# A change to a kernel

A Trainium2 kernel in raw Bass. Each change is traced through the code before it is run; then its result is given, and at the end why.

## The inputs

From the reference program:

~~~python
kernel_name = 'mk_prb_d1_jaxref_r8_336b27'
_drawn_inputs = setup_inputs
def setup_inputs(seed: int=0):
    np.random.seed(seed)
    _w = jnp.asarray
    def _L0_attn_setup():
        import jax, jax.numpy as jnp
        import numpy as np
        EPS = 1e-06
        def _rmsnorm(x, scale):
            var = jnp.mean(jnp.square(x), axis=-1, keepdims=True)
            return x * jax.lax.rsqrt(var + EPS) * scale
        key = jax.random.key(seed)
        ks = jax.random.split(key, 6)
        B, S, D, H, Dh = (2, 256, 128, 16, 64)
        x = jax.random.normal(ks[0], (B, S, D), dtype=jnp.float32)
        norm_scale = jnp.ones((D,), dtype=jnp.float32)
        wq = jax.random.normal(ks[1], (D, H, Dh), dtype=jnp.float32) / np.sqrt(D)
        wk = jax.random.normal(ks[2], (D, H, Dh), dtype=jnp.float32) / np.sqrt(D)
        wv = jax.random.normal(ks[3], (D, H, Dh), dtype=jnp.float32) / np.sqrt(D)
        w_out = jax.random.normal(ks[4], (H, Dh, D), dtype=jnp.float32) / np.sqrt(H * Dh)
        b_out = jnp.zeros((D,), dtype=jnp.float32)
        return {'x': x, 'norm_scale': norm_scale, 'wq': wq, 'wk': wk, 'wv': wv, 'w_out': w_out, 'b_out': b_out}
    _L0_attn_in = _L0_attn_setup()
    def _L0_ffn_setup():
        import jax, jax.numpy as jnp
        import numpy as np
        EMB, HID, E, TOPK = (128, 512, 8, 2)
        key = jax.random.key(seed)
        ks = jax.random.split(key, 10)
        s = 0.02
        return {'x': jax.random.normal(ks[0], (4, 256, EMB), jnp.float32), 'rw1': s * jax.random.normal(ks[1], (EMB, HID), jnp.float32), 'rb1': jnp.zeros((HID,), jnp.float32), 'rw2': s * jax.random.normal(ks[2], (HID, E), jnp.float32), 'rb2': jnp.zeros((E,), jnp.float32), 'w1': s * jax.random.normal(ks[3], (E, EMB, HID), jnp.float32), 'b1': jnp.zeros((E, HID), jnp.float32), 'w2': s * jax.random.normal(ks[4], (E, HID, EMB), jnp.float32), 'b2': jnp.zeros((E, EMB), jnp.float32)}
    _L0_ffn_in = _L0_ffn_setup()
    _d = {'L0_attn_x': _L0_attn_in['x'], 'L0_attn_norm_scale': _L0_attn_in['norm_scale'], 'L0_attn_wq': _L0_attn_in['wq'], 'L0_attn_wk': _L0_attn_in['wk'], 'L0_attn_wv': _L0_attn_in['wv'], 'L0_attn_w_out': _L0_attn_in['w_out'], 'L0_attn_b_out': _L0_attn_in['b_out'], 'L0_ffn_rw1': _L0_ffn_in['rw1'], 'L0_ffn_rb1': _L0_ffn_in['rb1'], 'L0_ffn_rw2': _L0_ffn_in['rw2'], 'L0_ffn_rb2': _L0_ffn_in['rb2'], 'L0_ffn_w1': _L0_ffn_in['w1'], 'L0_ffn_b1': _L0_ffn_in['b1'], 'L0_ffn_w2': _L0_ffn_in['w2'], 'L0_ffn_b2': _L0_ffn_in['b2']}
    _x0 = _d['L0_attn_x']
    _d['L0_attn_x'] = jax.random.normal(jax.random.fold_in(jax.random.key(seed), 1), (16, 512, 128), dtype=_x0.dtype)
    del _x0
    return _d
def setup_inputs(seed=0):
    import zlib
    import numpy as np
    out = dict(_drawn_inputs(seed))
    spreads = {'L0_attn_norm_scale': (1.0, 0.2),
     'L0_attn_b_out': (0.0, 0.1),
     'L0_ffn_rb1': (0.0, 0.277),
     'L0_ffn_rb2': (0.0, 0.1),
     'L0_ffn_b1': (0.0, 0.46),
     'L0_ffn_b2': (0.0, 0.1)}
    factors = {}
    for name, (base, spread) in spreads.items():
        noise = np.random.default_rng([zlib.crc32(name.encode()), seed]).standard_normal(out[name].shape)
        drawn = base * np.exp(spread * noise) if base else spread * noise
        out[name] = jnp.asarray(drawn.astype(out[name].dtype))
    for name, factor in factors.items():
        out[name] = (out[name] * factor).astype(out[name].dtype)
    return out
~~~

## The kernel

This version passes the check below. Parts that the changes do not touch are left out, as marked.

~~~python
from contextlib import ExitStack
import numpy as np
import concourse.bass as bass
from concourse import mybir
F32 = mybir.dt.float32
F32R = mybir.dt.float32r
I32 = mybir.dt.int32
U32 = mybir.dt.uint32
ALU = mybir.AluOpType
ACT = mybir.ActivationFunctionType
AX = mybir.AxisListType
P = 128
D = 128
S = 512
H = 16
DH = 64
HP = H // 2
QT = S // P
E = 8
HID = 512
NC = HID // P
GB = 2 * HP
BIG = 1.0e30
ROW = 132
WARM = 16
WSPLIT = 24
PE_ORDER = ["S0 S1 T0 T1 kq T2 T3 inverse ahead attend spread route experts weighted".split()] * 2
DVE_ORDER = ["max0 turn0 inverse max1 low turn1 values sums side".split()] * 2
ACT_ORDER = ["exp00 turn0 high exp01 exp10 turn1 exp11 values hi side".split()] * 2
TURN_ON = [["dve", "act"], ["dve", "act"], ["dve", "act"], ["dve", "act"]]
VALUES_ON = [["dve", "act", "dve", "act"], ["dve", "act", "dve", "act"]]
HIGH_ON = ["dve", "dve", "dve", "dve"]
PLAN = {
    -5: [("rows",)],
    -2: [("turn",), ("in",)],
    0: [("h", 0), ("halves", 0), ("h", 1), ("halves", 1), ("h", 2), ("halves", 2), ("h", 3)],
    1: [("out",)],
    3: [("y",)],
    5: [("back",), ("add", 0)],
    6: [("add", 1)],
}
OWN = {0: {-1: [("turn",)]}, -1: {2: [("y",)], 3: [("back",), ("add", 0), ("add", 1)]}}
AHEAD = {
    1: [("halves", 3)],
}
HOLD = {"S0": (0.9, 4.0), "S1": (0.7, 5.3), "T": (0.5, 1.9), "kq": (0.8, 1.8), "V": (0.8, 1.6), "PV": (3.6, 1.1), "R": (0.2, 1.1), "OP": (1.7, 1.1), "h1": (0.8, 3.1), "w2": (2.9, 1.0), "xg": (0.5, 3.9), "yT": (0.6, 3.9), "r1": (0.8, 2.8), "hT": (0.6, 2.8), "xT": (0.5, 3.4), "oT": (0.5, 1.7), "other": (0.9, 1.2)}
ORDERS = {"dve": DVE_ORDER, "act": ACT_ORDER}
class Queues:
    def __init__(self):
        self.items = {"pe": [], "dve": [], "act": [], "pool": [], "sp": []}
        self.open = {k: [] for k in self.items}
        self.count = {}
        self.value = {}
    def add(self, engine, make, needs=(), name=None, step=1, sem=None, place="side"):
        key = None
        if name is not None:
            key = sem or (engine + "_" + name[0])
            self.count.setdefault(key, 0)
        self.open[engine].append((place, make, [n for n in needs if n is not None], name, key, step))
    def close(self, odd=0):
        for engine, waiting in self.open.items():
            order = ORDERS[engine][odd] if engine in ORDERS else ["side"]
            for place, make, needs, name, key, step in sorted(waiting, key=lambda w: order.index(w[0])):
                if key is not None:
                    self.count[key] += step
                    self.value[name] = (key, self.count[key])
                self.items[engine].append((make, needs, key, step))
            waiting.clear()
    def emit(self, engine, eng, sems):
        seen = {}
        for make, needs, key, step in self.items[engine]:
            for sem, value in (self.value[n] for n in needs):
                if seen.get(sem, 0) < value:
                    eng.wait_ge(sems[sem], value)
                    seen[sem] = value
            ins = make(eng)
            if key is not None:
                ins.then_inc(sems[key], step)
def block_kernel(nc, x, wq, wk, wv, wout, ns, bout, rw1, rb1, rw2, rb2, w1, w2, bias, ident, tri, consts, out):
    T = x.shape[0]
    NB = T // S
    GROUPS = NB * GB
    PAIRS = NB * HP
    REGION = T + S
    NT = (2 * T) // S + E - 1
    EARLY = NB // 2
    FIRST = EARLY * GB + 10
    LAST = NB - 1
    q = Queues()
    add = q.add
    with ExitStack() as ctx:
        def sb(name, shape, dt=F32, to=ctx):
            return to.enter_context(nc.sbuf_tensor(name, shape, dt))
        xin = sb("xin", [P, 3, QT, D])
        idn = sb("idn", [P, P])
        TRI = sb("TRI", [P, P])
        ONES = sb("ONES", [P, P])
        CON = sb("CON", [P, 3, QT * E])
        TILES = sb("TILES", [P, NT])
        WQ = sb("WQ", [P, 2, H * DH], F32R)
        WK = sb("WK", [P, 2, H * DH], F32R)
        WV = sb("WV", [P, 2, H * DH], F32R)
        WO = sb("WO", [P, HP, D])
        RB2 = sb("RB2", [P, 1])
        RB1 = sb("RB1", [P, NC])
        RB1H = sb("RB1H", [P, NC])
        NS = sb("NS", [P, 1])
        BO = sb("BO", [P, 1])
        HALF = sb("HALF", [P, 2 * QT])
        bn = sb("bn", [P, QT, 6])
        mv = sb("mv", [P, NB, QT, 2])
        sqi = sb("sqi", [P, 2 * QT])
        sqo = sb("sqo", [P, NB, 2 * QT])
        HR = sb("HR", [P, QT, D])
        PAD = sb("PAD", [P, QT, ROW])
        TOK = sb("TOK", [P, NB * QT], I32)
        HT = sb("HT", [P, 2, 2, S], F32R)
        V = sb("V", [P, QT, H * DH])
        QS = sb("QS", [P, 2, 2, S], F32R)
        KS = sb("KS", [P, 2, 2, S], F32R)
        PR = sb("PR", [P, 8, S])
        PT = sb("PT", [P, 4, QT, S])
        NM = sb("NM", [P, 8])
        junk = sb("junk", [1, 4])
        RS = sb("RS", [P, 2, 2, QT])
        RI = sb("RI", [P, 2, 32])
        RT = sb("RT", [P, 2, 32])
        RB = sb("RB", [P, 2, S])
        OT = sb("OT", [P, 4, S])
        acc = sb("acc", [P, QT, D])
        LG = sb("LG", [P, QT, E])
        gt = sb("gt", [P, 8, QT, E])
        gm = sb("gm", [P, 8, QT])
        PM = sb("PM", [P, 2, QT + 1, E])
        IDX = sb("IDX", [P, 2, 2, QT], U32)
        BIN = sb("BIN", [P, E, 16])
        BT = sb("BT", [P, 2, 16])
        IDW = sb("IDW", [P, 4, QT, 2])
        tot = sb("tot", [1, 4, E])
        toti = sb("toti", [1, 2, E], I32)
        tix = sb("tix", [1, 3, NT])
        tic = sb("tic", [1, NT, E])
        REG = sb("REG", [1, 2 * NT + E], I32)
        with ExitStack() as routing:
            XQ = sb("XQ", [P, 2, QT, D], F32, routing)
            XR = sb("XR", [P, 2, 2, QT, ROW], F32, routing)
            XT = sb("XT", [P, 2, S], F32R, routing)
            R1 = sb("R1", [P, 2, HID], F32R, routing)
            R2 = sb("R2", [P, NC, 32], F32, routing)
            HS = sb("HS", [P, NC, S], F32, routing)
            TH = sb("TH", [P, 2, S], F32, routing)
            LG4 = sb("LG4", [P, S], F32, routing)
            RAW = sb("RAW", [P, 2, 512], F32, routing)
            SPL = sb("SPL", [P, 2, 2, 512], F32R, routing)
        E1 = sb("E1", [P, 2, 512], F32R)
        E2 = sb("E2", [P, 2, 512], F32R)
        XG = sb("XG", [P, 2, QT, ROW])
        X2 = sb("X2", [P, 2, S], F32R)
        HH = sb("HH", [P, NC, 2, S], F32R)
        ZZ = sb("ZZ", [P, 4, S])
        ZT = sb("ZT", [P, 2, S])
        YT = sb("YT", [P, S])
        YS = sb("YS", [P, 2, QT, D])
        l_rows = nc.dram_tensor("l_rows", (2, 2 * QT, P), F32, kind="Internal").ap()
        slots = nc.dram_tensor("slots", (E * REGION + (E - 1) * S, ROW), F32, kind="Internal").ap()
        w_tab = nc.dram_tensor("w_tab", (2, E, P, 2 * 512), F32, kind="Internal").ap()
        b_tab = nc.dram_tensor("b_tab", (E, P, 16), F32, kind="Internal").ap()
        pairs = [ctx.enter_context(nc.psum_tensor(f"pair{i}", [P, 2, 512], F32)) for i in range(4)]
# ... lines 169 to 172 left out
        def take(kind, choices):
            work, hold = HOLD.get(kind, HOLD["other"])
            c = min(choices, key=lambda c: max(due[k] for k in c))
            now[0] = max(now[0], *(due[k] for k in c)) + work
            for k in c:
                due[k] = now[0] + hold
            return c[0]
        def xbank(kind):
            return take(kind, [(k,) for k in range(8)])
        def pair_of_banks(t):
            return take("S%d" % (t % 2), [(k, k + 1) for k in range(0, 8, 2)])
        xv = x.rearrange("(b t p) d -> b p t d", t=QT, p=P)
        ov = out[0:T].rearrange("(b t p) d -> b p t d", t=QT, p=P)
        def load(name, dst, src):
            add("sp", lambda e: e.dma_start(dst, src), name=("load", name), step=16, sem="load_" + name)
        def load_x(b):
            if b < NB:
                add("sp", lambda e: e.dma_start(xin[:, b % 3], xv[b]), needs=[("st", b - 3)] if b >= 3 else [],
                    name=("x", b), step=16, sem=f"x_{b % 3}")
        def load_q(r):
            if r < NB:
                add("sp", lambda e: e.dma_start(XQ[:, r % 2], xv[r]), needs=[("xc", r - 2), ("bn", r - 2)] if r >= 2 else [],
                    name=("xq", r), step=16, sem=f"xq_{r % 2}")
# ... lines 196 to 199 left out
        def three(e, ps, w, m):
            e.matmul(ps, w[1], m[0], start=True, stop=False)
            e.matmul(ps, w[0], m[1], start=False, stop=False)
            return e.matmul(ps, w[0], m[0], start=False, stop=True)
# ... lines 204 to 215 left out
        def stage_raw(n):
            src = (w1 if n < E else w2)[:, n % E * 512:(n % E + 1) * 512]
            add("sp", lambda e: e.dma_start(RAW[:, n % 2], src), needs=[("slo", n - 2)] if n >= 2 else [],
                name=("raw", n), step=16, sem=f"raw_{n % 2}")
# ... lines 220 to 225 left out
        def store_split(n):
            add("sp", lambda e: e.dma_start(w_tab[n // E][n % E].rearrange("p (a c) -> p a c", a=2), SPL[:, n % 2].bitcast(F32)),
                needs=[("slo", n)], name=("tab", n), step=16, sem=f"tab_{n % 2}")
        def stats(r):
            for t in range(QT):
                add("dve", lambda e, t=t: e.bn_stats(bn[:, t, :], XQ[:, r % 2, t, :]),
                    needs=[("xq", r), ("mv", r - 1) if r else None], name=("bn", r))
            for t in range(QT):
                add("dve", lambda e, t=t: e.bn_aggr(mv[:, r, t, :], bn[:, t, :]), needs=[("bn", r)], name=("mv", r))
            old = ("pow", r - 1) if r else None
            add("dve", lambda e: e.tensor_scalar(sqi[:, 0:QT], mv[:, r, :, 1], 1.0, 1e-5, ALU.mult, ALU.add),
                needs=[("mv", r), old], name=("var", r, 0))
            add("dve", lambda e: e.tensor_scalar(sqi[:, QT:2 * QT], mv[:, r, :, 1], 1.0 + 1e-6, 1e-11, ALU.mult, ALU.add),
                needs=[("mv", r), old], name=("var", r, 1))
            add("pool", lambda e: e.tensor_tensor(sqo[:, r], sqi[:], HALF[:], ALU.pow), needs=[("var", r, 1), ("half",)],
                name=("pow", r))
# ... lines 242 to 247 left out
        def attention_rows(b):
# ... lines 249 to 252 left out
            add("pool", lambda e: e.tensor_tensor(HR[:], HR[:], rr, ALU.mult), needs=[("hc", b), ("pow", b)], name=("hr", b))
        def routed_rows(r):
            mean = mv[:, r, :, 0:1].to_broadcast(full)
            rx = sqo[:, r, 0:QT].unsqueeze(2).to_broadcast(full)
            a, c = (XR[:, r % 2, k, :, 0:D] for k in range(2))
            old = [("sc", r - 2), ("xT", r - 2)] if r >= 2 else []
            add("pool", lambda e: e.tensor_tensor(c, XQ[:, r % 2], mean, ALU.subtract), needs=[("mv", r), ("xq", r), *old],
                name=("xc", r))
            add("pool", lambda e: e.tensor_tensor(a, c, rx, ALU.mult), needs=[("xc", r), ("pow", r), *old], name=("xr", r, 0))
            add("pool", lambda e: e.tensor_tensor(c, c, rx, ALU.mult), needs=[("xr", r, 0)], name=("xr", r, 1))
            for k in range(2):
                tok = XR[:, r % 2, k, :, D:D + 1].bitcast(I32)
                add("pool", lambda e, tok=tok: e.iota(tok, [[P, QT], [0, 1]], base=r * S, channel_multiplier=1),
                    needs=[*old, ("spare",)], name=("tok", r))
        def turn_h(b):
            bk = xbank("hT")
            def make(e):
                for t in range(QT):
                    m = e.transpose(bank[bk][:, t * P:(t + 1) * P], HR[:, t, :], idn[:])
                return m
            add("pe", make, needs=[("hr", b) if b else ("hc", 0), ("load", "id"), freed.get(bk)], name=("hT", b))
            old = [("V", b - 2, 1, QT - 1), ("q", b * HP - HP - 1)] if b >= 2 else []
            hi, lo = HT[:, b % 2, 0, :], HT[:, b % 2, 1, :]
            add("dve", lambda e: e.tensor_scalar(hi, bank[bk], NS[:], None, ALU.mult),
                needs=[("hT", b), ("load", "ns"), *old], name=("hTs", b, 0))
            add("dve", lambda e: e.scalar_tensor_tensor(lo, bank[bk], NS[:], hi, ALU.mult, ALU.subtract),
                needs=[("hTs", b, 0)], name=("hTs", b, 1))
            freed[bk] = ("hTs", b, 1)
        def turn_x(r):
            bk = xbank("xT")
            def make(e):
                for t in range(QT):
                    m = e.transpose(bank[bk][:, t * P:(t + 1) * P], XR[:, r % 2, 0, t, 0:D], idn[:])
                return m
            add("pe", make, needs=[("xr", r, 0), ("load", "id"), freed.get(bk)], name=("xT", r))
            old = [("r1", r - 1, NC - 1)] if r else []
            add("act", lambda e: e.copy(XT[:, 0, :], bank[bk]), needs=[("xT", r), *old], name=("xTs", r, 0))
            add("dve", lambda e: e.tensor_tensor(XT[:, 1, :], bank[bk], XT[:, 0, :], ALU.subtract),
                needs=[("xTs", r, 0), *old], name=("xTs", r, 1))
            freed[bk] = ("xTs", r, 1)
        def values(b, f, t):
            bk = xbank("V")
            h = [HT[:, b % 2, k, t * P:(t + 1) * P] for k in range(2)]
            w = [WV[:, k, f * 512:(f + 1) * 512] for k in range(2)]
            add("pe", lambda e: three(e, bank[bk], h, w), needs=[("hTs", b, 1), ("wlo", "wv", f), freed.get(bk)],
                name=("V", b, f, t))
            old = [("PV", b * HP - HP + 4 * f + 3)] if b else []
            dst = V[:, t, f * 512:(f + 1) * 512]
            if VALUES_ON[f][t] == "act":
                add("act", lambda e: e.copy(dst, bank[bk]), needs=[("V", b, f, t), *old], name=("Vs", b, f, t), place="values")
            else:
                add("dve", lambda e: e.tensor_copy(dst, bank[bk]), needs=[("V", b, f, t), *old], name=("Vs", b, f, t), place="values")
            freed[bk] = ("Vs", b, f, t)
        def tiles_of(n, key):
            A = KS if key else QS
            return A[:, n % 2, 0, :], A[:, n % 2, 1, :]
        def project(n, key):
            b, p = divmod(n, HP)
            M, name = (WK, "k") if key else (WQ, "q")
            bk = xbank("kq")
            w = [M[:, k, p * P:(p + 1) * P] for k in range(2)]
            h = [HT[:, b % 2, k, :] for k in range(2)]
            add("pe", lambda e: three(e, bank[bk], w, h), needs=[("hTs", b, 1), ("wlo", "w" + name, p // 4), freed.get(bk)],
                name=(name, n))
            hi, lo = tiles_of(n, key)
            old = [("S", n - 2, QT - 1)] if n >= 2 else []
            add("act", lambda e: e.copy(hi, bank[bk]), needs=[(name, n), *old], name=(name + "hi", n), place="high")
            add("dve", lambda e: e.tensor_tensor(lo, bank[bk], hi, ALU.subtract), needs=[(name + "hi", n), *old],
                name=(name + "lo", n), place="low")
            freed[bk] = (name + "lo", n)
        def scores(n, t):
            bk = pair_of_banks(t)
            at[t % 2] = bk
            qh, ql = tiles_of(n, False)
            kh, kl = tiles_of(n, True)
            cols = slice(t * P, (t + 1) * P)
            half = [slice(0, DH), slice(DH, P)]
            def make(e):
                for k, (a, c) in enumerate(((qh, kl), (qh, kh), (ql, kh))):
                    for j in range(2):
                        m = e.matmul(bank[bk + j], a[half[j], cols], c[half[j], :], start=(k == 0), stop=(k == 2))
                return m
            add("pe", make, needs=[("qlo", n), ("klo", n), freed.get(bk), freed.get(bk + 1)], name=("S", n, t))
        at = [0, 0]
        def maxima(n, t):
            both = pairs[at[t % 2] // 2]
            add("dve", lambda e: e.tensor_reduce(NM[:, 2 * t:2 * t + 2], both[:], AX.X, ALU.max, negate=True),
                needs=[("S", n, t), ("exp", n - 1, t, 1) if n else None], name=("max", n, t), place=f"max{t % 2}")
        def probs(n, t, j):
            k = 2 * t + j
            bk = at[t % 2] + j
            add("act", lambda e: e.activation(PR[:, k, :], bank[bk], ACT.Exp, bias=NM[:, k:k + 1],
                                              accum_out=RS[:, n % 2, j, t:t + 1]),
                needs=[("max", n, t), ("T", n - 1, t) if n else ("warm",), ("ri", n - 2) if n >= 2 else None],
                name=("exp", n, t, j), place=f"exp{t % 2}{j}")
            freed[bk] = ("exp", n, t, j)
        def turn_probs(n, t):
            two = [xbank("T"), xbank("T")]
            def make(e):
                for j in range(2):
                    for c in range(QT):
                        for r in range(2):
                            rows = slice(r * DH, r * DH + DH)
                            at = (j * QT + c) * DH
                            m = e.transpose(bank[two[r]][:, at:at + DH], PR[rows, 2 * t + j, c * P:(c + 1) * P], idn[rows, rows])
                return m
            add("pe", make, needs=[("exp", n, t, 0), ("exp", n, t, 1), freed.get(two[0]), freed.get(two[1])], name=("T", n, t))
            old = [("PV", n - 2)] if n >= 2 else []
            if n == 1:
                old = [("wlo", "wk", 0), ("wlo", "wk", 1), ("wlo", "wq", 0), ("wlo", "wq", 1), ("wlo", "wv", 1), ("wlo", "r1", 0)]
            dst = [PT[:, n % 2 * 2:n % 2 * 2 + 2, :, t * P + r * DH:t * P + r * DH + DH] for r in range(2)]
            src = [bank[two[r]].rearrange("p (j c q) -> p j c q", j=2, c=QT) for r in range(2)]
            for r in range(2):
                last[n % 2, TURN_ON[t][r]] = ("PT", n, t, r)
                if TURN_ON[t][r] == "act":
                    add("act", lambda e, r=r: e.copy(dst[r], src[r]), needs=[("T", n, t), *old], name=("PT", n, t, r),
                        place=f"turn{t % 2}")
                else:
                    add("dve", lambda e, r=r: e.tensor_copy(dst[r], src[r]), needs=[("T", n, t), *old], name=("PT", n, t, r),
                        place=f"turn{t % 2}")
                freed[two[r]] = ("PT", n, t, r)
        last = {}
        def weighted(n):
            b, p = divmod(n, HP)
            bk = xbank("PV")
            def make(e):
                for k in range(QT):
                    for j in range(2):
                        h = 2 * p + j
                        m = e.matmul(bank[bk][j * DH:(j + 1) * DH, :], V[:, k, h * DH:(h + 1) * DH],
                                     PT[:, n % 2 * 2 + j, k, :], start=(k == 0), stop=(k == QT - 1))
                return m
            add("pe", make, needs=[*[v for (k, _), v in last.items() if k == n % 2], *[("Vs", b, p // 4, t) for t in range(QT)],
                                   freed.get(bk)], name=("PV", n))
            add("dve", lambda e: e.tensor_tensor(OT[:, n % 4, :], bank[bk], RB[:, n % 2, :], ALU.mult),
                needs=[("PV", n), ("RB", n), ("OP", (n - 4) | 1) if n >= 4 else None], name=("OT", n))
            freed[bk] = ("OT", n)
        def denominators(n):
            add("dve", lambda e: e.reciprocal(RI[:, n % 2, 0:2 * QT], RS[:, n % 2].rearrange("p h t -> p (h t)")),
                needs=[("exp", n, QT - 1, 1), ("rt", n - 2) if n >= 2 else ("ri0",)], name=("ri", n), place="inverse")
            if n < PAIRS - 1:
                add("dve", lambda e: e.transpose(RT[:, n % 2], RI[:, n % 2]),
                    needs=[("ri", n), ("rrow", n - 2) if n >= 2 else None], name=("rt", n), place="inverse")
        def spread(n):
            if n == PAIRS - 1:
                bk = xbank("R")
                wide = HR[:].rearrange("p t (h d) -> p t h d", h=2)
                add("dve", lambda e: e.tensor_copy(wide, RI[:, n % 2, 0:2 * QT].rearrange("p (h t) -> p t h", h=2).unsqueeze(3)
                                                   .to_broadcast([P, QT, 2, DH])),
                    needs=[("ri", n), ("hT", LAST)], name=("rw",))
                def make(e):
                    for t in range(QT):
                        m = e.transpose(bank[bk][:, t * P:(t + 1) * P], HR[:, t, :], idn[:])
                    return m
                add("pe", make, needs=[("rw",), freed.get(bk)], name=("R", n))
                add("dve", lambda e: e.tensor_copy(RB[:, n % 2, :], bank[bk]), needs=[("R", n), ("OT", n - 2)],
                    name=("RB", n), sem="last")
                freed[bk] = ("RB", n)
                return
            for k in range(4):
                add("sp", lambda e, k=k: e.dma_start(l_rows[n % 2][:, k * 32:k * 32 + 32], RT[k * 32:k * 32 + 2 * QT, n % 2]),
                    needs=[("rt", n), ("RB", n - 2) if n >= 2 else None], name=("rrow", n), step=16, sem=f"rrow_{n % 2}")
            add("sp", lambda e: e.dma_start(RB[:, n % 2, :], l_rows[n % 2].rearrange("(h t) q -> h (t q)", h=2).unsqueeze(1)
                                            .to_broadcast([2, DH, S])),
                needs=[("rrow", n), ("OT", n - 2) if n >= 2 else None], name=("RB", n), step=16, sem=f"RB_{n % 2}")
        def project_out(n):
            b, p = divmod(n, HP)
            bk = xbank("OP")
            add("pe", lambda e: e.matmul(bank[bk], WO[:, p - 1, :], OT[:, (n - 1) % 4, :], start=True, stop=False),
                needs=[("OT", n - 1), ("load", "wo"), freed.get(bk)], name=("OPa", n))
            add("pe", lambda e: e.matmul(bank[bk], WO[:, p, :], OT[:, n % 4, :], start=False, stop=True),
                needs=[("OT", n)], name=("OP", n))
            dst = acc[:].rearrange("p t d -> p (t d)")
            if p == 1:
                add("dve", lambda e: e.tensor_scalar(dst, bank[bk], BO[:], None, ALU.add),
                    needs=[("OP", n), ("load", "bo"), ("oT", b - 1) if b else None], name=("acc", n), place="sums")
            else:
                add("dve", lambda e: e.tensor_tensor(dst, bank[bk], dst, ALU.add), needs=[("OP", n), ("acc", n - 2)],
                    name=("acc", n), place="sums")
            freed[bk] = ("acc", n)
        def finish(b):
            bk = xbank("oT")
            def make(e):
                for t in range(QT):
                    m = e.transpose(bank[bk][:, t * P:(t + 1) * P], acc[:, t, :], idn[:])
                return m
            add("pe", make, needs=[("acc", b * HP + HP - 1), freed.get(bk)], name=("oT", b))
            rows = xin[:, b % 3].rearrange("p t d -> p (t d)")
            if EARLY <= b < LAST:
                add("dve", lambda e: e.tensor_copy(rows, bank[bk]), needs=[("oT", b), ("hc", b)], name=("sum", b))
            else:
                add("dve", lambda e: e.tensor_tensor(rows, bank[bk], rows, ALU.add),
                    needs=[("oT", b), ("x", b), ("hc", b), ("again",) if b == LAST else None], name=("sum", b))
            freed[bk] = ("sum", b)
            if b < EARLY or b == LAST:
                add("sp", lambda e: e.dma_start(ov[b], xin[:, b % 3]), needs=[("sum", b)], name=("st", b), step=16,
                    sem=f"st_{b % 3}")
            else:
                old = chain()
                for t in range(QT):
                    add("pool", lambda e, t=t: e.indirect_dma_start(
                        out, bass.IndirectOffsetOnAxis(ap=TOK[:, b * QT + t:b * QT + t + 1].bitcast(U32), axis=0),
                        xin[:, b % 3, t, :], None, compute_op=ALU.add),
                        needs=[("sum", b), ("TOK",), *old], name=("st", b), step=16, sem="sadd")
                adds.append(("st", b))
        adds = []
        def chain():
            if adds:
                return [adds[-1]]
            return [("st", b) for b in range(EARLY - 3, EARLY)] + [("base",), ("spare_out",)]
        def router(r, c):
            bk = xbank("r1")
            w = [R1[:, k, c * P:(c + 1) * P] for k in range(2)]
            m = [XT[:, k, :] for k in range(2)]
            add("pe", lambda e: three(e, bank[bk], w, m), needs=[("xTs", r, 1), ("wlo", "r1", 0), freed.get(bk)],
                name=("r1", r, c))
            add("act", lambda e: e.activation(TH[:, c % 2, :], bank[bk], ACT.Tanh, bias=RB1H[:, c:c + 1], scale=0.5),
                needs=[("r1", r, c), ("rb1h",), ("hs", r, c - 2) if c >= 2 else (("hs", r - 1, c + 2) if r else None)],
                name=("th", r, c))
            add("act", lambda e: e.activation(HS[:, c, :], bank[bk], ACT.Identity, bias=RB1[:, c:c + 1]),
                needs=[("r1", r, c), ("load", "rb1"), ("lg", r - 1) if r else None], name=("hz", r, c))
            freed[bk] = ("hz", r, c)
            add("pool", lambda e: e.tensor_tensor(TH[:, c % 2, :], TH[:, c % 2, :], HS[:, c, :], ALU.mult),
                needs=[("th", r, c), ("hz", r, c)], name=("tz", r, c))
            add("pool", lambda e: e.tensor_tensor(HS[:, c, :], HS[:, c, :], TH[:, c % 2, :], ALU.add),
                needs=[("tz", r, c)], name=("hs", r, c))
        def logits(r):
            bk = xbank("lg")
            def make(e):
                for c in range(NC):
                    m = e.matmul(bank[bk][32 * c:32 * c + 32, :], R2[:, c, :], HS[:, c, :], start=True, stop=True,
                                 tile_position=(0, 32 * c))
                return m
            add("pe", make, needs=[("hs", r, NC - 1), ("load", "r2"), freed.get(bk)], name=("lg", r))
            add("dve", lambda e: e.tensor_scalar(LG4[:], bank[bk], 0.5, RB2[:], ALU.mult, ALU.add),
                needs=[("lg", r), ("load", "rb2"), ("lgT", r - 1) if r else None], name=("lgs", r))
            freed[bk] = ("lgs", r)
        iota8, iota72, regions = (CON[:, k, :] for k in range(3))
        def turn_logits(r):
            bk = xbank("lgT")
            def make(e):
                for t in range(QT):
                    m = e.transpose(bank[bk][:, t * P:(t + 1) * P], LG4[:, t * P:(t + 1) * P], idn[:])
                return m
            add("pe", make, needs=[("lgs", r), ("load", "id"), freed.get(bk)], name=("lgT", r))
            parts = bank[bk].rearrange("p (t c e) -> p t e c", t=QT, c=NC)[:, :, 0:E]
            add("dve", lambda e: e.tensor_reduce(LG[:], parts, AX.X, ALU.add),
                needs=[("lgT", r), ("gate", r - 1, 6) if r else None], name=("gate", r, 0))
            freed[bk] = ("gate", r, 0)
        def choose(r, part):
            def step(k, make, *more):
                add("dve", make, needs=[("gate", r, k - 1), *more], name=("gate", r, k))
            def flat(t):
                return t.rearrange("p t e -> p (t e)")
            def wide(t):
                return t.unsqueeze(2).to_broadcast([P, QT, E])
            def grid(t):
                return t.rearrange("p (t e) -> p t e", t=QT)
            eq, code, one, two, rest, mask = (gt[:, k] for k in range(6))
            m0, m1, i0, i1, gap, th = (gm[:, k] for k in range(6))
            if part == 0:
                done = [("pos", r - 1), ("tanh", r - 1), ("gate", r - 1, 24)] if r else []
                step(1, lambda e: e.tensor_reduce(m0, LG[:], AX.X, ALU.max), ("load", "consts"), *done)
                step(2, lambda e: e.tensor_tensor(eq, LG[:], wide(m0), ALU.is_ge))
                step(3, lambda e: e.scalar_tensor_tensor(flat(code), flat(eq), -64.0, iota72, ALU.mult, ALU.add))
                step(4, lambda e: e.tensor_reduce(i0, code, AX.X, ALU.min))
                step(5, lambda e: e.tensor_tensor(one, grid(iota8), wide(i0), ALU.is_equal))
                step(6, lambda e: e.scalar_tensor_tensor(flat(rest), flat(one), -BIG, flat(LG[:]), ALU.mult, ALU.add))
            if part == 1:
                step(7, lambda e: e.tensor_reduce(m1, rest, AX.X, ALU.max))
                step(8, lambda e: e.tensor_tensor(eq, rest, wide(m1), ALU.is_ge))
                step(9, lambda e: e.scalar_tensor_tensor(flat(code), flat(eq), -64.0, iota72, ALU.mult, ALU.add))
                step(10, lambda e: e.tensor_reduce(i1, code, AX.X, ALU.min))
                step(11, lambda e: e.tensor_tensor(two, grid(iota8), wide(i1), ALU.is_equal))
                step(12, lambda e: e.tensor_tensor(mask, one, two, ALU.add))
                step(13, lambda e: e.tensor_tensor(gap, m0, m1, ALU.subtract))
                add("act", lambda e: e.activation(th, gap, ACT.Tanh, scale=0.5), needs=[("gate", r, 13)], name=("tanh", r))
            if part == 2:
                for t in range(QT):
                    add("dve", lambda e, t=t: e.tensor_tensor(PM[:, r % 2, t + 1], PM[:, r % 2, t], mask[:, t], ALU.add),
                        needs=[("gate", r, 12), ("pm", r, t - 1) if t else (("pm", r - 1, QT) if r else ("pm0",)),
                               ("pos", r - 2) if r >= 2 else None], name=("pm", r, t))
                add("dve", lambda e: e.tensor_copy(PM[:, 1 - r % 2, 0], PM[:, r % 2, QT]),
                    needs=[("pm", r, QT - 1), ("pos", r - 1) if r else None], name=("pm", r, QT))
        def place(r):
            bk = xbank("pos")
            mask = gt[:, 5].rearrange("p t e -> p (t e)")
            base = PM[:, r % 2, 0:QT].rearrange("p t e -> p (t e)")
            def make(e):
                e.matmul(bank[bk][:, 0:QT * E], TRI[:], mask, start=True, stop=False)
                return e.matmul(bank[bk][:, 0:QT * E], ONES[:], base, start=False, stop=True)
            add("pe", make, needs=[("gate", r, 12), ("pm", r, QT - 1), ("load", "tri"), ("one",), freed.get(bk)],
                name=("pos", r))
            at, chosen = gt[:, 6], gt[:, 7]
            add("dve", lambda e: e.tensor_tensor(at.rearrange("p t e -> p (t e)"), bank[bk][:, 0:QT * E], regions, ALU.add),
                needs=[("pos", r), ("load", "consts")], name=("at", r))
            freed[bk] = ("at", r)
            for k in range(2):
                add("dve", lambda e, k=k: e.tensor_tensor(chosen, gt[:, 2 + k], at, ALU.mult),
                    needs=[("at", r), ("row", r, k - 1) if k else None], name=("pk", r, k))
                add("dve", lambda e, k=k: e.tensor_reduce(gm[:, 6 + k], chosen, AX.X, ALU.add),
                    needs=[("pk", r, k), ("to", r - 1, k) if r else None], name=("row", r, k))
                add("dve", lambda e, k=k: e.tensor_copy(IDX[:, r % 2, k], gm[:, 6 + k]),
                    needs=[("row", r, k), ("sc", r - 2) if r >= 2 else None], name=("to", r, k))
                add("dve", lambda e, k=k: e.tensor_scalar(XR[:, r % 2, k, :, D + 1], gm[:, 5], 0.5 - k, 0.5, ALU.mult, ALU.add),
                    needs=[("tanh", r), ("spare",), ("sc", r - 2) if r >= 2 else None], name=("wt", r, k))
            add("dve", lambda e: e.tensor_copy(junk[:, 2:3], junk[:, 0:1]), needs=[("to", r, 1), ("wt", r, 1)], name=("gate", r, 24))
        def scatter(r):
            for k in range(2):
                for t in range(QT):
                    add("pool", lambda e, k=k, t=t: e.indirect_dma_start(
                        slots, bass.IndirectOffsetOnAxis(ap=IDX[:, r % 2, k, t:t + 1], axis=0), XR[:, r % 2, k, t, :], None),
                        needs=[("gate", r, 24), ("tok", r), ("xr", r, 1)], name=("sc", r), step=16, sem=f"sc_{r % 2}")
        def totals():
            bk = xbank("cnt")
            add("pe", lambda e: e.matmul(bank[bk][:, 0:E], ONES[:], PM[:, LAST % 2, QT], start=True, stop=True),
                needs=[("pm", LAST, QT - 1), freed.get(bk)], name=("cnt",))
            last = [("cnt",)]
            def step(k, make):
                add("dve", make, needs=[*last], name=("tot", k))
                last[0] = ("tot", k)
            one = slice(0, 1)
            nt, end, beg, cnt = (tot[:, k] for k in range(4))
            i = TILES[one, :]
            ex, st, j = (tix[:, k] for k in range(3))
            cmp = tic[:]
            grid = [1, NT, E]
            step(0, lambda e: e.tensor_copy(cnt, bank[bk][one, 0:E]))
            freed[bk] = ("tot", 0)
            step(1, lambda e: e.tensor_tensor(REG[:, 2 * NT:2 * NT + E], cnt, regions[one, 0:E], ALU.add))
            step(2, lambda e: e.tensor_scalar(toti[:, 0], cnt, float(S - 1), None, ALU.add))
            step(3, lambda e: e.tensor_scalar(toti[:, 1], toti[:, 0], 9, None, ALU.logical_shift_right))
            step(4, lambda e: e.tensor_copy(nt, toti[:, 1]))
            step(5, lambda e: e.tensor_tensor_scan(end, ONES[one, 0:E], nt, 0.0, ALU.mult, ALU.add))
            step(6, lambda e: e.tensor_tensor(cmp, i.unsqueeze(2).to_broadcast(grid), end.unsqueeze(1).to_broadcast(grid), ALU.is_gt))
            step(7, lambda e: e.tensor_reduce(ex, cmp, AX.X, ALU.add))
            step(8, lambda e: e.tensor_tensor(cmp, cmp, end.unsqueeze(1).to_broadcast(grid), ALU.mult))
            step(9, lambda e: e.tensor_reduce(st, cmp, AX.X, ALU.max))
            step(10, lambda e: e.tensor_tensor(j, i, st, ALU.subtract))
            step(11, lambda e: e.tensor_scalar(j, j, float(S), -float(S), ALU.mult, ALU.add))
            step(12, lambda e: e.scalar_tensor_tensor(REG[:, NT:2 * NT], ex, float(REGION), j, ALU.mult, ALU.add))
            step(13, lambda e: e.tensor_scalar(REG[:, 0:NT], ex, float(E - 1), None, ALU.min))
        def pads(ex):
            def make(e):
                r = e.value_load(REG[:, 2 * NT + ex:2 * NT + ex + 1], min_val=0, max_val=E * REGION - S)
                return e.dma_start(slots[bass.ds(r, S)].rearrange("(t p) d -> p t d", p=P), PAD[:])
            add("sp", make, needs=[("tot", 13), ("pad",), ("sc", LAST), ("sc", LAST - 1)], name=("pads", ex), step=16, sem="pads")
        def fetch_rows(i):
            def rows(e):
                row = e.value_load(REG[:, NT + i:NT + i + 1], min_val=0, max_val=E * REGION + (E - 2) * S)
                return e.dma_start(XG[:, i % 2], slots[bass.ds(row, S)].rearrange("(t p) d -> p t d", p=P))
# ... lines 604 to 615 left out
                def offsets(e):
                    ex = e.value_load(REG[:, i:i + 1], min_val=0, max_val=E - 1)
                    return e.dma_start(BT[:, i % 2], b_tab[bass.ds(ex, 1)].rearrange("a p c -> p (a c)"))
# ... lines 619 to 622 left out
            def make(e):
                for t in range(QT):
                    m = e.transpose(bank[bk][:, t * P:(t + 1) * P], XG[:, i % 2, t, 0:D], idn[:])
                return m
# ... lines 627 to 645 left out
        def expert_halves(i, c):
# ... lines 647 to 652 left out
            if HIGH_ON[c] == "act":
                add("act", lambda e: e.copy(hi, ZZ[:, r]), needs=[("s", n), old], name=("hi", n), sem="hi_act", place="hi")
            else:
                add("dve", lambda e: e.tensor_copy(hi, ZZ[:, r]), needs=[("s", n), old], name=("hi", n), sem="hi_dve")
# ... lines 657 to 681 left out
        def add_rows(i, ts):
            old = [] if adds and adds[-1][:2] == ("sadd", i) else chain()
            for t in ts:
                add("pool", lambda e, t=t: e.indirect_dma_start(
                    out, bass.IndirectOffsetOnAxis(ap=IDW[:, i % 4, t, 0:1].bitcast(U32), axis=0), YS[:, i % 2, t, :], None,
                    compute_op=ALU.add),
                    needs=[("ys", i), *old], name=("sadd", i, ts[0]), step=16, sem="sadd")
            adds.append(("sadd", i, ts[0]))
# ... lines 690 to 714 left out
        add("dve", lambda e: e.memset(ONES[:], 1.0), name=("one",))
        add("dve", lambda e: e.memset(RI[:], 0.0), name=("ri0",))
        add("pool", lambda e: e.memset(HALF[:], -0.5), name=("half",))
        add("dve", lambda e: e.memset(PR[:, 7, :], 1.0), name=("ones",))
        for k in range(WARM):
            add("pe", lambda e: e.matmul(bank[7][:, 0:256], PR[:, 7, 0:P], PR[:, 7, 0:256], start=True, stop=True),
                needs=[("ones",)], name=("warm",))
        freed[7] = ("warm",)
        stats(0)
        split_weights("wk", wk_s, WK, [0], on="dve")
        first_rows()
        split_weights("wq", wq_s, WQ, [0], DH ** -0.5, on="dve")
        add("pool", lambda e: e.memset(XR[:].rearrange("p a k t d -> p (a k t) d")[:, :, D:ROW], 0.0), name=("spare",))
        routed_rows(0)
        turn_h(0)
        for key in (True, False):
            q.close()
            project(0, key)
        q.close()
        split_weights("wv", wv_s, WV, [0])
        split_weights("wk", wk_s, WK, [1], on="dve")
        split_weights("wv", wv_s, WV, [1])
        split_weights("wq", wq_s, WQ, [1], DH ** -0.5, on="dve")
        split_weights("r1", r1_s, R1, [0])
        add("dve", lambda e: e.tensor_scalar(RB1H[:], RB1[:], 0.5, None, ALU.mult), needs=[("load", "rb1")], name=("rb1h",))
        add("dve", lambda e: e.memset(PM[:, 0, 0], 0.0), name=("pm0",))
        add("pool", lambda e: e.memset(PAD[:], 0.0), name=("pad0",))
        add("pool", lambda e: e.iota(PAD[:, :, D:D + 1].bitcast(I32), [[P, QT], [0, 1]], base=T, channel_multiplier=1),
            needs=[("pad0",)], name=("pad",))
        add("pool", lambda e: e.iota(TOK[:], [[P, NB * QT]], base=0, channel_multiplier=1), name=("TOK",))
        turn_x(0)
        def starting(G):
            if G == 10:
                add("pool", lambda e: e.tensor_scalar(BIN[:, :, 8:16], BIN[:, :, 0:8], 0.5, None, ALU.mult),
                    needs=[("load", "bias")], name=("bhalf",))
            if G == 11:
                add("sp", lambda e: e.dma_start(b_tab.rearrange("e p c -> p e c"), BIN[:]), needs=[("bhalf",), ("load", "bias")],
                    name=("b_tab",), step=16, sem="b_tab")
            if G == 13:
                add("sp", lambda e: e.dma_start(out[T:T + S].rearrange("(t p) d -> p t d", p=P), PAD[:, :, 0:D]),
                    needs=[("pad0",)], name=("spare_out",), step=16, sem="spare_out")
            if 14 <= G < 14 + E - 1:
                k = G - 14
                add("sp", lambda e: e.dma_start(slots[E * REGION + k * S:E * REGION + (k + 1) * S]
                                                .rearrange("(t p) d -> p t d", p=P), PAD[:]),
                    needs=[("pad",)], name=("pads", "x", k), step=16, sem="pads")
            if G == 22:
                add("sp", lambda e: e.dma_start(out[EARLY * S:T], x[EARLY * S:T]), name=("base",), step=16, sem="base")
        def splitting(G):
            n, ph = divmod(G - WSPLIT, 2)
            if ph == 0 and 0 <= n < 2 * E:
                stage_raw(n)
            if ph == 0 and 0 <= n - 1 < 2 * E:
                split_raw(n - 1)
            if ph == 1 and 0 <= n - 1 < 2 * E:
                store_split(n - 1)
        def attending(G):
            b, g = divmod(G, GB)
            if g == 0 and b == 0:
                for t in range(QT):
                    values(0, 0, t)
            if g == 0 and 0 < b < NB:
                values(b, 0, 2)
                values(b, 0, 3)
            if b < NB and g in (4, 8):
                values(b, 1, g // 2 - 2)
                values(b, 1, g // 2 - 1)
            if b + 1 < NB and g == 12:
                values(b + 1, 0, 0)
                values(b + 1, 0, 1)
            n = (G - 4) // 2
            if G % 4 == 2 and 1 <= n < PAIRS:
                project_out(n)
            if g == 5 and b:
                finish(b - 1)
            if b + 1 < NB and g == 9:
                turn_h(b + 1)
            if b + 1 < NB and g == 5:
                attention_rows(b + 1)
            if g == 12 and b:
                load_x(b + 2)
        def route(G):
            r, h = divmod(G, 8)
            if 0 < r <= NB:
                if h == 0:
                    choose(r - 1, 1)
                    choose(r - 1, 2)
                if h == 1:
                    place(r - 1)
                if h == 2:
                    scatter(r - 1)
            if r >= NB:
                return
            if h in (0, 2):
                router(r, h)
                router(r, h + 1)
            if h == 5:
                logits(r)
                load_q(r + 2)
            if h == 6:
                turn_logits(r)
            if h == 7:
                choose(r, 0)
            if r + 1 < NB:
                if h == 3:
                    stats(r + 1)
                if h == 4:
                    routed_rows(r + 1)
                if h == 7:
                    turn_x(r + 1)
        def counting(G):
            k = G - 8 * NB
            if k == 2:
                totals()
            if 4 <= k < 8:
                pads(2 * k - 8)
                pads(2 * k - 7)
            if k == 5:
                fetch_weights(0, 0)
            if k == 6:
                fetch_weights(0, 1)
            if k == 8:
                fetch_rows(0)
                fetch_rows(1)
        def step(i, what, c=0):
            if what == "rows" and i >= 2:
                fetch_rows(i)
            if what == "in" and i:
                fetch_weights(i, 0)
            if what == "out" and i:
                fetch_weights(i, 1)
            if what == "turn":
                turn_rows(i)
            if what == "h":
                expert_in(i, c)
            if what == "halves":
                expert_halves(i, c)
            if what == "y":
                expert_out(i)
            if what == "back":
                give_back(i)
            if what == "add":
                add_rows(i, (2 * c, 2 * c + 1))
        def steps(G, plan):
            for i in range((G - FIRST) // 3 + 3, (G - FIRST) // 3 - 4, -1):
                if 0 <= i < NT:
                    d = G - FIRST - 3 * i
                    own = OWN.get(i - NT if i else 0)
                    for what in plan.get(d, ()):
                        if not own or all(what not in w for w in own.values()):
                            step(i, *what)
                    for what in own.get(d, ()) if own and plan is PLAN else ():
                        step(i, *what)
        def experts(G):
            steps(G, PLAN)
        def halves_after(G):
            steps(G, AHEAD)
        def again(G):
            if G == GROUPS + 2:
                add("sp", lambda e: e.dma_start(xin[:, LAST % 3], ov[LAST]), needs=[adds[-1], ("hc", LAST)], name=("again",),
                    step=16, sem="again")
        def group(G):
            n, odd = divmod(G, 2)
            live = G < GROUPS
            m = (G - 1) // 2
            old = [(m, 2 * ((G - 1) % 2) + t) for t in range(2)] if 1 <= G <= GROUPS else []
            even = G % 2 == 0 and 1 <= G <= GROUPS
            def score(t):
                if live:
                    scores(n, 2 * odd + t)
                    maxima(n, 2 * odd + t)
                    for j in range(2):
                        probs(n, 2 * odd + t, j)
            for part in PE_ORDER[odd]:
                if part in ("S0", "S1"):
                    score(int(part[1]))
                elif part in ("T0", "T1"):
                    if old:
                        turn_probs(*old[int(part[1])])
                elif part == "kq":
                    if live and n + 1 < PAIRS:
                        project(n + 1, odd == 0)
                elif part == "inverse":
                    if even:
                        denominators(G // 2 - 1)
                elif part == "ahead":
                    halves_after(G)
                elif part == "attend":
                    attending(G)
                elif part == "spread":
                    if even:
                        spread(G // 2 - 1)
                elif part == "route":
                    route(G)
                elif part == "experts":
                    starting(G)
                    splitting(G)
                    counting(G)
                    experts(G)
                    again(G)
                elif part == "weighted":
                    if odd and 0 <= G - 3 < GROUPS:
                        weighted((G - 3) // 2)
            q.close(odd)
        q.close()
        for G in range(GROUPS + 6):
            group(G)
        sems = {k: ctx.enter_context(nc.semaphore("s_" + k)) for k in q.count}
        block = ctx.enter_context(nc.Block())
        @block.sync
        def _(eng):
            q.emit("sp", eng, sems)
            for k, v in q.count.items():
                if k.startswith(("st_", "sadd", "spare_out", "base", "rrow", "tab", "b_tab", "sc_", "pads")):
                    eng.wait_ge(sems[k], v)
        @block.tensor
        def _(eng):
            q.emit("pe", eng, sems)
        @block.vector
        def _(eng):
            q.emit("dve", eng, sems)
        @block.scalar
        def _(eng):
            q.emit("act", eng, sems)
        @block.gpsimd
        def _(eng):
            q.emit("pool", eng, sems)
def arrange(a):
    f = np.ascontiguousarray
    x = a["L0_attn_x"]
    T = x.shape[0] * x.shape[1]
    nt = (2 * T) // S + E - 1
    lane = np.tile(np.arange(E, dtype=np.float32), QT)
# ... lines 948 to 950 left out
    return {
# ... lines 952 to 967 left out
        "consts": f(np.tile(consts, (P, 1))),
    }
def kernel(**inputs):
# ... lines 971 to 975 left out
    args = [nc.dram_tensor(f"in_{n}", v.shape, F32, kind="ExternalInput").ap() for n, v in arrays.items()]
    args.append(nc.dram_tensor("out_0", (shape[0] * shape[1] + S, D), F32, kind="ExternalOutput").ap())
# ... lines 978 to 981 left out
~~~

## The check

Each version is built for the chip and then run in the instruction-level simulator with its race detector on. The run must end, and the outputs must be finite and agree with the reference within bounds. A version can fail by a data race, a semaphore race, a deadlock, NaN or inf, wrong values, a read of memory that it has not written, or a refusal by the build. The simulator fills memory that was never written with NaN and refuses most reads of bytes that still belong to an earlier tile.

## Change 1, to the kernel above

~~~diff
--- before.py
+++ after.py
@@ -83,8 +83,10 @@
     PAIRS = NB * HP
     REGION = T + S
     NT = (2 * T) // S + E - 1
-    EARLY = NB // 2
-    FIRST = EARLY * GB + 10
+    ROUTE = 5
+    STEP = 4
+    EARLY = ROUTE * NB // GB
+    FIRST = ROUTE * NB + 10
     LAST = NB - 1
     q = Queues()
     add = q.add
@@ -337,7 +339,7 @@
         def maxima(n, t):
             both = pairs[at[t % 2] // 2]
             add("dve", lambda e: e.tensor_reduce(NM[:, 2 * t:2 * t + 2], both[:], AX.X, ALU.max, negate=True),
-                needs=[("S", n, t), ("exp", n - 1, t, 1) if n else None], name=("max", n, t), place=f"max{t % 2}")
+                needs=[("S", n, t), *([("exp", n - 1, t, 0), ("exp", n - 1, t, 1)] if n else [])], name=("max", n, t), place=f"max{t % 2}")
         def probs(n, t, j):
             k = 2 * t + j
             bk = at[t % 2] + j
@@ -389,7 +391,7 @@
             freed[bk] = ("OT", n)
         def denominators(n):
             add("dve", lambda e: e.reciprocal(RI[:, n % 2, 0:2 * QT], RS[:, n % 2].rearrange("p h t -> p (h t)")),
-                needs=[("exp", n, QT - 1, 1), ("rt", n - 2) if n >= 2 else ("ri0",)], name=("ri", n), place="inverse")
+                needs=[("exp", n, QT - 1, 0), ("exp", n, QT - 1, 1), ("rt", n - 2) if n >= 2 else ("ri0",)], name=("ri", n), place="inverse")
             if n < PAIRS - 1:
                 add("dve", lambda e: e.transpose(RT[:, n % 2], RI[:, n % 2]),
                     needs=[("ri", n), ("rrow", n - 2) if n >= 2 else None], name=("rt", n), place="inverse")
@@ -794,36 +796,36 @@
             if g == 12 and b:
                 load_x(b + 2)
         def route(G):
-            r, h = divmod(G, 8)
+            r, h = divmod(G, ROUTE)
             if 0 < r <= NB:
                 if h == 0:
+                    choose(r - 1, 0)
+                if h == 1:
                     choose(r - 1, 1)
                     choose(r - 1, 2)
-                if h == 1:
+                if h == 2:
                     place(r - 1)
-                if h == 2:
+                if h == 3:
                     scatter(r - 1)
             if r >= NB:
                 return
-            if h in (0, 2):
-                router(r, h)
-                router(r, h + 1)
-            if h == 5:
+            if h in (0, 1):
+                router(r, 2 * h)
+                router(r, 2 * h + 1)
+            if h == 3:
                 logits(r)
                 load_q(r + 2)
-            if h == 6:
+            if h == 4:
                 turn_logits(r)
-            if h == 7:
-                choose(r, 0)
             if r + 1 < NB:
-                if h == 3:
+                if h == 1:
                     stats(r + 1)
+                if h == 2:
+                    routed_rows(r + 1)
                 if h == 4:
-                    routed_rows(r + 1)
-                if h == 7:
                     turn_x(r + 1)
         def counting(G):
-            k = G - 8 * NB
+            k = G - ROUTE * NB
             if k == 2:
                 totals()
             if 4 <= k < 8:
@@ -856,9 +858,9 @@
             if what == "add":
                 add_rows(i, (2 * c, 2 * c + 1))
         def steps(G, plan):
-            for i in range((G - FIRST) // 3 + 3, (G - FIRST) // 3 - 4, -1):
+            for i in range((G - FIRST) // STEP + 3, (G - FIRST) // STEP - 4, -1):
                 if 0 <= i < NT:
-                    d = G - FIRST - 3 * i
+                    d = G - FIRST - STEP * i
                     own = OWN.get(i - NT if i else 0)
                     for what in plan.get(d, ()):
                         if not own or all(what not in w for w in own.values()):
~~~

### Trace

1. The diff, hunk by hunk.
 - Constants: adds `ROUTE = 5` and `STEP = 4`; EARLY and FIRST now derive from ROUTE. Touches which blocks store plainly, the `base` copy, and the expert start.
 - `maxima`: a further need, `("exp", n - 1, t, 0)`, before the write of NM.
 - `denominators`: a further need, `("exp", n, QT - 1, 0)`, before the read of RS.
 - `route`: period 8 becomes 5, and all phases move except that of router c = 0, 1, which stays at h = 0. Touches XR, XQ, XT, gt, gm, PM, IDX, semaphores `sc_0`/`sc_1`, and the PSUM banks picked by `take`.
 - `counting`: origin moves from 8*NB to ROUTE*NB.
 - `steps`: tile spacing goes from 3 to 4 groups.

2. Constants. x is (16, 512, 128), so T = 8192, NB = 16, GB = 16, GROUPS = 256, PAIRS = 128 and NT = 32 + 7 = 39. EARLY was 8 and is now 5*16//16 = 5. FIRST was 138 and is now 90. `base` at G = 22 copies rows 2560 to 8191. Plain stores cover blocks 0 to 4 and block 15. The first accumulate is `add_rows(0, ...)` at d = 5, G = 95, while `finish(4)` runs at G = 85. `chain()` then names st 2, 3 and 4, `base` and `spare_out`. st(3) carries the count of st(0) on `st_0`, and st(4) that of st(1) on `st_1`. The early rows are therefore ordered before the adds. Block 15 overlaps `base`, but `again` waits for `adds[-1]`, whose chain starts with `base`.

3. `maxima` and `denominators`. Both new names are produced by `probs`, through `name=("exp", n, t, j)`. For `maxima` they belong to pair n-1, issued earlier on ACT. For `denominators(n)`, called at even G = 2n+2, both exps of t = 3 came at G = 2n+1. The `add` key is "act_exp" for all of them, and these only strengthen waits. ACT's exp(n-1) depends on max(n-1), never on max(n), so no cycle arises here.

4. `steps` with spacing 4. Tile i is centred on G = 90 + 4i, so tile 38 is at 242. The range of i gives d from about rem-12 to rem+12, which covers -5 to 6. Its y is at 244, and back and adds at 245. Tile 37 has y at 241, back at 243 and its second adds at 244. `again` is traced at G = 258, after every add, and `finish(15)` at 261. The loop runs to 261, so both are included. Does y(i) at d = 3 still precede the next tile's E2 load? That load is at d = 1 of tile i+1, which is d = 5 of tile i: yes. The bodies of `turn_rows`, `expert_in`, `expert_halves`, `expert_out`, `give_back` and `fetch_weights` are wholly or partly left out and are not guessed at.

5. `counting`. The origin is 80. Route with r = 16 gives `choose(15, 0)` at 80, `choose(15, 1)` and `choose(15, 2)` at 81, `place(15)` at 82 and `scatter(15)` at 83. `totals()` is at 82, after `("pm", 15, 3)` has been queued at 81. `pads` start at 84, after the scatter at 83. The last `store_split(15)` is at G = 24 + 32 + 1 = 57, well before `fetch_weights(0, 0)` at 85. This order holds.

6. `route`, DVE and PE side. In period r the phases are:
 - h = 0: choose(r-1, 0), router c = 0, 1
 - h = 1: choose parts 1 and 2, router c = 2, 3, stats(r+1)
 - h = 2: place(r-1), routed_rows(r+1)
 - h = 3: scatter(r-1), logits(r), load_q(r+2)
 - h = 4: turn_logits(r), turn_x(r+1)
 
 turn_logits(r) writes LG after `("gate", r-1, 6)`, queued at h = 0 of the same period. choose(r, 0) at the next h = 0 names `("gate", r-1, 24)`, queued at h = 2 of this period. turn_x(r+1) overwrites XT and needs `("r1", r, 3)`, queued at h = 1. All these producers are earlier.

7. `route`, Pool side. Does the new place of `routed_rows` still follow the scatter whose buffer it reuses? XR has two slots. The lines are `old = [("sc", r - 2), ("xT", r - 2)] if r >= 2 else []` and the first Pool subtract with `needs=[("mv", r), ("xq", r), *old]`. Called as routed_rows(r+1), it needs `("sc", r-1)`. The passing code had scatter(r-1) at h = 2 and routed_rows(r+1) at h = 4, so the producer came first. Now routed_rows(r+1) is at h = 2 and scatter(r-1) at h = 3.

8. By hand:
 - G = 2: r = 0, h = 2, routed_rows(1). Index 1 is below 2, so old is empty and it runs.
 - G = 7: divmod(7, 5) = (1, 2), so place(0), then routed_rows(2). Its subtract into XR slot 0 needs `("sc", 0)`.
 - G = 8: divmod(8, 5) = (1, 3), so scatter(0): 2*4 = 8 indirect DMAs on Pool, each adding 16 to `sc_0`. The recorded value of `("sc", 0)` is 128.
 
 Middle period r = 8: routed_rows(9) at G = 42 needs `("sc", 7)`, issued at G = 43. Last use r = 14: routed_rows(15) at G = 72 needs `("sc", 13)`, issued at G = 73. Every period has the inversion.

9. Could the queue builder reorder or drop the wait? `close` sorts by place only, Pool has just "side", and `q.close(odd)` runs at the end of each group, so the items of G = 7 go to Pool before those of G = 8. `emit` looks values up after all groups are queued, so `("sc", 0)` resolves without an error to ("sc_0", 128). `seen` is empty for `sc_0` on Pool, hence `eng.wait_ge(sems["sc_0"], 128)` is emitted before the subtract. Could another engine raise `sc_0`? The printed increments are only in `scatter`, all via `add("pool", ...)`. Pool's instruction stream is sequential (the Trainium skill's architecture overview gives each engine its own stream and program counter), so it cannot reach the DMAs behind its own wait.

10. What follows the stall: Pool also owes `pow`, `hr`, the router's `hs` and the accumulating stores. PE, DVE and ACT then stop at their next need from it.

11. Weighing. The EARLY, FIRST, STEP and `counting` moves close on the printed lines, and the added exp needs are only stronger. The phase move in `route` makes Pool wait for `sc_0` to reach 128 before it issues the eight DMAs that raise it. This is certain on every schedule and is met in the second routing period. No race or bad read appears before it in the printed lines. The forecast is a deadlock, with Pool stuck at routed_rows(2).

Verdict before the run: it deadlocks (chance of passing: 2 in 100).

### Result

The version deadlocked.

~~~text
DeadlockException: Deadlock detected!
simulate(): machine quiescent with 6 timeline(s) still parked — deadlock:
  Core 0: PL waits for an instruction of its own.
  Core 0: PL is stuck at I-34559 (EventSemaphore, just before kernel.py:261): s_sc_0 (Sem196) is 0 and must be >= 128. PL I-34572 (DMACopy, kernel.py:565) would add 16, but comes 9 instructions after this wait, on the same engine; 63 more instructions would add to it.
  Core 0: DVE is stuck at I-22876 (EventSemaphore, just before kernel.py:292): s_act_xTs (Sem155) is 2 and must be >= 3. ACT I-29681 (TensorCopy, kernel.py:291) would add 1, but ACT is stuck at it; 13 more instructions would add to it.
  Core 0: PE is stuck at I-4640 (EventSemaphore, just before kernel.py:287): s_pool_xr (Sem138) is 4 and must be >= 5. PL I-34563 (TensorTensor, kernel.py:263) would add 1, but comes 3 instructions after I-34559, where PL is stuck; 27 more instructions would add to it.
  Core 0: SP is stuck at I-114 (EventSemaphore, just before kernel.py:415): s_dve_rt (Sem172) is 4 and must be >= 5. DVE I-22893 (StreamTranspose, kernel.py:396) would add 1, but comes 10 instructions after I-22876, where DVE is stuck; 122 more instructions would add to it.
  Core 0: ACT is stuck at I-29681 (TensorCopy, kernel.py:291): s_pe_xT (Sem154) is 2 and must be >= 3. PE I-4644 (Matmult, kernel.py:287) would add 1, but comes 4 instructions after I-4640, where PE is stuck; 13 more instructions would add to it.
~~~

## Trying a fix

Step 8 found it: `s_sc_0` is 0, 128 is wanted, and Pool's own `DMACopy` comes 9 instructions later. The moved `routed_rows` phase is at fault. It must follow `scatter(r - 1)`; h == 3 supplies that order and still precedes `turn_x(r + 1)`. The wait itself protects XR.

~~~diff
--- before.py
+++ after.py
@@ -821,5 +821,5 @@
                 if h == 1:
                     stats(r + 1)
-                if h == 2:
+                if h == 3:
                     routed_rows(r + 1)
                 if h == 4:
~~~

At h == 3 `route` queues the eight scatters of r - 1 before `routed_rows(r + 1)`, so the count of 128 can be reached, and h == 4 still transposes afterwards. The printed waits for XR, XQ, IDX and PM name producers queued earlier. The remaining risk is a race behind the first fault: the shorter period and wider tile spacing may remove an ordering that a left-out wait relied on. The printed lines show none, so a pass is likely. Chance of passing: 77 in 100.

The patched version passed the check.

The run confirms that moving `routed_rows` alone ends the deadlock and passes the check; the patched version was not run on a chip. It cures the fault: the wait stays and its release is queued first. It keeps the shorter period and gives up one group of lead before `turn_x(r + 1)`. Moving `scatter(r - 1)` to h == 2, after `place(r - 1)`, would likely serve too, but no run tested it.

## Why change 1 failed

The deciding rule comes from the code: an in-order queue cannot pass its own wait, so where only that queue raises the count, enough of the increments must be queued first. The original kernel was protected by its phases: scatter at h == 2, `routed_rows` at h == 4. A chip would hang too: the Trainium skill's architecture page gives each engine one instruction stream, and its page on debugging hangs lists unsatisfiable semaphore waits as a cause.

The trace in hindsight. The forecast of a deadlock was right. Steps 7 to 9 decided it.

Step 8 is false in "Every period has the inversion": period 0 has an empty `old`, and period 15 calls no `routed_rows`, so it is periods 1 to 14.

Step 3 is false in "these only strengthen waits", repeated in step 11 as "only stronger". Both names share `act_exp`, and ACT_ORDER puts j = 0 before j = 1, so the highest value waited for is unchanged.

Step 4's "E2 load" rests on the partly left-out `fetch_weights`. Step 11's "close on the printed lines" therefore claims more than step 4 showed, since step 4 leaves the tile bodies unjudged.

The patched version keeps ROUTE, STEP, EARLY and the added needs, so its pass settles those doubts for the checker.

To carry over. When a software pipeline's phases are moved between groups, compare for each reused buffer the group that queues the release with the group that queues the wait. If both are on one in-order queue, the release must be queued first. If they are on different queues, the waits in front of the release must not lead back to the waiting instruction.
